# A change to a kernel

A Trainium2 kernel in raw Bass. Each change is traced through the code before it is run; then its result is given, and at the end why.

## The inputs

From the reference program:

~~~python
kernel_name = 'mk_adaln_ffn_d1_seqx_r8_3cc887'
~~~

The reference program's inputs, by name, type and shape:

~~~text
x: float32 [4, 256, 128]
cond_64: float32 [4, 64]
mask_BxS_bf1: bool [4, 256]
L0_cond_g_norm: float32 [128]
L0_cond_Wq: float32 [128, 1024]
L0_cond_Wkv: float32 [128, 128]
L0_cond_q_scale: float32 [64]
L0_cond_k_scale: float32 [64]
L0_cond_null_attn_bias: float32 [16]
L0_cond_w0: float32 [1, 128]
L0_cond_b0: float32 [128]
L0_cond_g0: float32 [128]
L0_cond_w1: float32 [128, 128]
L0_cond_b1: float32 [128]
L0_cond_g1: float32 [128]
L0_cond_w2: float32 [128, 16]
L0_cond_b2: float32 [16]
L0_cond_Wout: float32 [1024, 128]
L0_cond_g_out: float32 [128]
L0_ffn_n1_w: float32 [128]
L0_ffn_n2_w: float32 [128]
L0_ffn_wq: float32 [128, 128]
L0_ffn_wk: float32 [128, 128]
L0_ffn_wv: float32 [128, 128]
L0_ffn_wo: float32 [128, 128]
L0_ffn_qn_w: float32 [8]
L0_ffn_kn_w: float32 [8]
L0_ffn_gate_w: float32 [4, 128]
L0_ffn_e0_up: float32 [256, 128]
L0_ffn_e0_down: float32 [128, 256]
L0_ffn_e1_w1: float32 [256, 128]
L0_ffn_e1_w2: float32 [256, 128]
L0_ffn_e1_down: float32 [128, 256]
L0_ffn_e2_l1: float32 [256, 128]
L0_ffn_e2_l2: float32 [256, 256]
L0_ffn_e2_l3: float32 [256, 256]
L0_ffn_e2_l4: float32 [128, 256]
L0_ffn_e3_down: float32 [128, 128]
L0_ffn_e3_up: float32 [256, 128]
L0_ffn_e3_out: float32 [128, 256]
~~~

## The kernel

This version passes the check below. Parts that the changes do not touch are left out, as marked.

~~~python
from contextlib import ExitStack
import concourse.bass as bass
from concourse import mybir
F32 = mybir.dt.float32
BF16 = mybir.dt.bfloat16
U8 = mybir.dt.uint8
ALU = mybir.AluOpType
ACT = mybir.ActivationFunctionType
AX = mybir.AxisListType
P = 128
B, S, D = 4, 256, 128
T = S // P
H, DH = 16, 64
M = H // 2
HD = D // H
HID = 256
E = 4
SLOT = (0, 1, 0, 0, 1, 0)
PART_STEPS = 8
GROUPS = ((0, 2 * T, 0), (2 * T, T, 3072), (3 * T, T, 3072))
OFF = 32
DN = D - OFF
KEYS = S + 1
GT = 3 * P
EPS = 1.1920929e-07
FAR = 1e30
ROOM = 60.0
C_GN, C_N1, C_N2, C_QS, C_KS, C_NK, C_QN, C_KN = range(8)
R_GO, R_W0, R_B0, R_G0, R_B1, R_G1 = (D * i for i in range(6))
R_QS, R_KS, R_NV = (6 * D + DH * i for i in range(3))
R_QN, R_KN = 6 * D + 3 * DH, 6 * D + 3 * DH + HD
R_ALL = R_KN + HD
A_KK, A_V, A_W1, A_W2 = 0, P, P + DH, 2 * P + DH
A_Q = A_W2 + H
A_O = A_Q + H * DH
A_ALL = A_O + M * D
W_QKV = 0
W_O = W_QKV + 3 * D
W_G = W_O + DN
# ... lines 40 to 47 left out
W_DN = W_U3 + HID
W_ALL = W_DN + E * 2 * DN
def adaln_ffn(nc, x_d, cols_d, rows_d, small_d, mask_d, wa_d, wb_d, out_d):
    with ExitStack() as ctx:
        def sb(name, shape, dt=F32):
            return ctx.enter_context(nc.sbuf_tensor(name, shape, dt))
        def ps(name, shape):
            return ctx.enter_context(nc.psum_tensor(name, shape, F32))
        def sem(name):
            return ctx.enter_context(nc.semaphore(name))
        table_d = nc.dram_tensor("bias_table", (H, GT), F32, kind="Internal").ap()
        qinv_d = nc.dram_tensor("q_inverse_norms", (B, P, S), F32, kind="Internal").ap()
        null_d = nc.dram_tensor("null_weights", (H, S), F32, kind="Internal").ap()
        zinv_d = nc.dram_tensor("softmax_inverse_sums", (B, P, S), F32, kind="Internal").ap()
# ... lines 62 to 73 left out
        later = sb("later", [P, P])
        minus_half = sb("minus_half", [P, B * T])
        ln_eps = sb("ln_eps", [P, B * T])
        rms_eps = sb("rms_eps", [P, 4])
# ... lines 78 to 107 left out
        ksq = sb("ksq", [P, KEYS])
        kmx = sb("kmx", [P, KEYS])
        ksr = sb("ksr", [P, KEYS])
        kin = sb("kin", [P, KEYS])
        keo = sb("keo", [P, B, 2, KEYS])
        qt = sb("qt", [P, B, M, S])
        qmx = sb("qmx", [P, S])
        qsr = sb("qsr", [P, S])
        spread = sb("spread", [P, M, S])
        vn = sb("vn", [P, B, 3, DH])
        kf = sb("kf", [P, 2, KEYS])
        vf = sb("vf", [P, 3, DH])
        ocm = sb("ocm", [P, 3, 4, 32])
        probs = sb("probs", [P, 6, 1024])
        pb = [probs[:, i] for i in range(6)]
        px = sb("px", [P, 2, M, 2])
        o_raw = sb("o_raw", [P, M, S])
        qsq = o_raw[:]
        on = sb("on", [P, M, S])
        xb = on[:, 0:B, :]
        xk = probs[:, 0:2, :].rearrange("p a c -> p (a c)")[:, 0:B * KEYS].rearrange("p (b j) -> p b j", b=B)
        zmx = sb("zmx", [P, S])
        zin = sb("zin", [P, S])
        yn = sb("yn", [P, T, D])
        x2 = sb("x2", [P, B * T, D])
        qin = x2[:].rearrange("p (b t) d -> p b (t d)", b=B)
        sq_x = scratch[:]
        sum_sq = sb("sum_sq", [P, 4])
        ve_rms = sb("ve_rms", [P, 4])
        rs_rms = sb("rs_rms", [P, 4])
        hT2 = sb("hT2", [P, 4 * D])
        s64 = sb("s64", [P, 4, 2 * H])
        v64 = sb("v64", [P, 4, 2 * H])
        r64 = sb("r64", [P, 4, 2 * H])
        i64 = sb("i64", [P, 4, 2 * H])
        qk_raw = sb("qk_raw", [P, 4, 2 * D])
        keys_space = keo[:].rearrange("p b e j -> p (b e j)")
        sq2 = keys_space[:, 0:4 * 2 * D].rearrange("p (t c) -> p t c", t=4)
        qkn = qt[:, 2].rearrange("p m i -> p (m i)").rearrange("p (w t c) -> p w t c", w=2, t=B * T)
        parts = sb("parts", [P, 2, T * H, DH // HD, HD], BF16)
        rest = sb("rest", [P, 3, T * H, HD])
        v2 = qt[:, 0].rearrange("p m i -> p (m i)")[:, B * S:2 * B * S].rearrange("p (b t h d) -> p b t h d", b=B, t=T, h=H)
        ident_bf = sb("ident_bf", [P, P], BF16)
        later_bf = sb("later_bf", [P, P], BF16)
        gain2 = sb("gain2", [P, HD])
        v2f = sb("v2f", [P, T, H, 32])
        o2s = keys_space[:, B * S:B * S + 1024].rearrange("p (g c) -> p g c", g=2)
        rz2 = sb("rz2", [P, T * 4, 4, 1])
        ao = sb("ao", [P, T, D])
        aoT = sb("aoT", [P, S])
        lg = sb("lg", [P, B * T, E])
        ga = [sb(f"ga{i}", [P, B * T, E]) for i in range(6)]
        g1 = [sb(f"g1_{i}", [P, B * T]) for i in range(4)]
        gc = [sb(f"gc{i}", [P, B * T, E, E]) for i in range(3)]
        tri = sb("tri", [P, E, E])
        qT2 = qt[:, 0].rearrange("p m i -> p (m i)").bitcast(BF16)[:, 0:M * S].rearrange("p (m i) -> p m i", m=M)
        kT2 = qt[:, 1].rearrange("p m i -> p (m i)").bitcast(BF16).rearrange("p (e m i) -> p e m i", e=2, m=M)
        xfT = keys_space[:, 0:B * S].rearrange("p (b i) -> p b i", b=B)
        h0 = o_raw[:, 0:2, :]
        h1 = o_raw[:, 2:4, :]
        h2a = o_raw[:, 4:6, :]
        h2b = o_raw[:, 6:8, :]
        h2c = on[:, 0:2, :]
        h3a = on[:, 2, :]
        h3b = on[:, 3:5, :]
        th1 = on[:, 5:7, :]
        si1 = spread[:, 0:2, :]
        banks = ps("banks", [P, 4096])
        sc = banks[:, 0:2048]
        oa = banks[:, 2048:3072]
        tm = banks[:, 3072:4096]
        turned_bf = banks[:].bitcast(BF16)[:, 2048:4096]
        zb = tm[:, 0:512]
        mb = tm[:, 512:1024]
        names = """ld_x ld_cols ld_rows ld_small ld_mask ld_wa ld_wb
            consts zeroed cleared mask_ready shifts pos_ready
            bias_dve bias_pool bias_var bias_rstd bias_tanh_in bias_tanh bias_turn_in bias_turned bias_hT bias_mm1 bias_mm2
            bias_top table_ready null_ready table_stored bias_loaded
            x_parts x_stat x_var x_rstd xc_ready xt_done xb_ready k_proj v_proj q_proj kr_ready ksq_ready kss_done
            q_raw qsq_ready qss_done kmax_ready ksqrt_ready qmax_ready qsqrt_ready qinv_ready qinv_stored
            qinv_spread q_done keo_done vn_done kin_ready
            kf_ready vf_ready ocm_ready qk_chunk qk_x exp_done px_exp px_ready mult_done pv_done z_done o_evac
            zmax_done zinv_ready zinv_stored zinv_spread on_ready y_done y_parts y_stat y_var y_rstd y_norm x2_done
            r_stat r_var r_rstd h2_ready h2_turned hT2_ready qkv_done raw_ready sq2_ready s64_ready r64_ready qkn_ready
            v2_done sq_x_ready p3_dve
            v2f_ready operands_zeroed part_done parts_ready parts_turned operands2_ready qk2_chunk exp2_done pv2_done o2_evac o2_turned ao_ready ao_turned
            aoT_ready wo_done x3_done p4_dve
            f_stat f_var f_rstd f_ready f_turned xfT_ready gate_done lg_ready gate_w xs_ready gates
            gate_exp res_part u_done u_act silu_a h1_ready down_done res_done stored""".split()
        s = {n: sem(n) for n in names}
        block = ctx.enter_context(nc.Block())
        def spread_from(dram, b, g, e):
            src = dram[b]
            return bass.AP(tensor=src.tensor, offset=src.offset + (2 * g + e) * S, ap=[[0, DH], [32 * S, 4], [1, S]])
        def nulls_in(e):
            return bass.AP(tensor=null_d.tensor, offset=e * S, ap=[[2 * S, 1], [2 * S, M], [1, S]])
        def tiles(a, b):
            return a[:, bass.ds(T * b, T)]
        def quarter(a, h):
            return a[:, 4 * h:4 * (h + 1)]
        def raw_of(a, i):
            n = GROUPS[i][1]
            return a[:, n * (i // 2):n * (i // 2 + 1)]
        def halves(a, n):
            return a.rearrange("p (a c) -> p a c", a=n)
        @block.sync
        def _(sp):
            sp.dma_start(x[:], x_d.rearrange("(n p) d -> p n d", p=P)).then_inc(s["ld_x"], 16)
            sp.dma_start(rows[:], bass.AP(tensor=rows_d.tensor, offset=0, ap=[[0, P], [1, R_ALL]])).then_inc(s["ld_rows"], 16)
            sp.dma_start(cols[:], cols_d).then_inc(s["ld_cols"], 16)
            sp.dma_start(small[:], small_d).then_inc(s["ld_small"], 16)
            sp.dma_start(wa[:], wa_d).then_inc(s["ld_wa"], 16)
            sp.dma_start(mask_u8[:], mask_d).then_inc(s["ld_mask"], 16)
            sp.dma_start(wb[:], wb_d).then_inc(s["ld_wb"], 16)
            def spread_queries(b):
                sp.wait_ge(s["qinv_ready"], b + 1)
                sp.dma_start(qinv_d[b], qin[:, b]).then_inc(s["qinv_stored"], 16)
                sp.wait_ge(s["qinv_stored"], 16 * (b + 1))
                if not isinstance(b, int):
                    sp.wait_ge(s["q_done"], b)
                for g in range(2):
                    for e in range(2):
                        sp.dma_start(spread[DH * e:DH * (e + 1), 4 * g:4 * g + 4], spread_from(qinv_d, b, g, e)).then_inc(s["qinv_spread"], 16)
# ... lines 231 to 264 left out
        def _(pool):
            n = [0]
            def step(ins):
                n[0] += 1
                ins.then_inc(s["zeroed"], 1)
                pool.wait_ge(s["zeroed"], n[0])
            pool.iota(pos[:], pattern=[[P, T]], base=0, channel_multiplier=1,
                      allow_small_or_imprecise_dtypes=True).then_inc(s["pos_ready"], 1)
            for buf, value in ((minus_half, -0.5), (ln_eps, 1e-5), (ident, 0.0), (later, 0.0), (last_row, 0.0), (sum_rows, 0.0),
                               (tri, 1.0), (half_ones, 0.5), (rms_eps, EPS * D)):
                pool.memset(buf[:], value)
# ... lines 276 to 279 left out
                               pattern=[[1, P]], channel_multiplier=-1)
            pool.memset(last_row[:, P - 1:P], 1.0)
            for k in range(4):
                pool.memset(sum_rows[:, k, k:k + 1], 1.0)
            pool.affine_select(out=tri[:], in_=tri[:], compare_op=ALU.is_ge, fill=0.0, base=-1,
                               pattern=[[1, E], [-1, E]], channel_multiplier=0).then_inc(s["consts"], 1)
            def rstd(var, eps, ve_, out, ready, done, count, base):
                pool.wait_ge(ready, base + 1)
                pool.tensor_tensor(ve_, var, eps[:, 0:var.shape[1]], ALU.add).then_inc(count, 1)
                pool.wait_ge(count, base + 1)
                pool.tensor_tensor(out, ve_, minus_half[:, 0:var.shape[1]], ALU.pow).then_inc(done, 1)
            pool.wait_ge(s["consts"], 1)
            rstd(mv_x[:, :, 1], ln_eps, ve_x[:], rs_x[:], s["x_stat"], s["x_rstd"], s["x_var"], 0)
            rstd(bmv[:, :, 1], ln_eps, bve[:], brs[:], s["bias_var"], s["bias_rstd"], s["bias_pool"], 0)
            for buf in (vn, px, table, ebx, zeros, keo, v2f):
                pool.memset(buf[:], 0.0)
            pool.tensor_copy(ident_bf[:], ident[:])
            pool.tensor_copy(later_bf[:], later[:]).then_inc(s["cleared"], 1)
            rstd(bmv[:, :, 1], ln_eps, bve[:], brs[:], s["bias_var"], s["bias_rstd"], s["bias_pool"], 1)
            def queries(b):
                pool.wait_ge(s["qinv_spread"], 64 * (b + 1))
                pool.tensor_tensor(qt[:, b], qt[:, b], spread[:], ALU.mult).then_inc(s["q_done"], 1)
            def operands(b):
                pool.wait_ge(s["keo_done"], 2 * (b + 1))
                pool.wait_ge(s["vn_done"], T)
                pool.wait_ge(s["mask_ready"], 1)
                pool.wait_ge(s["qk_chunk"], 6 * b)
                pool.wait_ge(s["qk_x"], b)
                pool.tensor_copy(kf[:], keo[:, b]).then_inc(s["kf_ready"], 1)
                pool.wait_ge(s["z_done"], 2 * b)
                pool.tensor_copy(vf[:], vn[:, b])
                pool.tensor_tensor(ocm[:], sum_rows[:, None, :, :].to_broadcast([P, 3, 4, 32]),
                                   mask[:, b, :, None, None].to_broadcast([P, 3, 4, 32]), ALU.mult).then_inc(s["vf_ready"], 1)
            def normalised(b):
                pool.wait_ge(s["zinv_spread"], 64 * (b + 1))
                pool.wait_ge(s["o_evac"], 2 * (b + 1))
                pool.wait_ge(s["y_done"], b)
                pool.tensor_tensor(on[:], o_raw[:], spread[:], ALU.mult).then_inc(s["on_ready"], 1)
                rstd(mv[:, :, 1], ln_eps, ve[:], rs[:], s["y_stat"], s["y_rstd"], s["y_var"], b)
            pool.memset(parts[:], 0.0)
            queries(0)
            operands(0)
            with pool.Fori(1, B - 1) as b:
                queries(b)
            operands(1)
            queries(B - 1)
            normalised(0)
            operands(2)
            normalised(1)
            def group_rstd(i):
                n = GROUPS[i][1]
                rstd(sum_sq[:, 0:n], rms_eps, ve_rms[:, 0:n], rs_rms[:, 0:n], s["r_stat"], s["r_rstd"], s["r_var"], i)
            def values2_in_place(b):
                pool.wait_ge(s["pv2_done"], 2 * b)
                pool.tensor_copy(v2f[:, :, :, 0:HD], v2[:, b]).then_inc(s["v2f_ready"], 1)
            operands(B - 1)
            group_rstd(0)
            pool.wait_ge(s["qk_chunk"], 6 * (B - 1))
            pool.memset(qt[:, 1], 0.0).then_inc(s["operands_zeroed"], 1)
            normalised(B - 2)
            group_rstd(1)
            pool.wait_ge(s["v2_done"], 1)
            values2_in_place(0)
            normalised(B - 1)
            group_rstd(2)
            pool.wait_ge(s["v2_done"], 3)
            with pool.Fori(1, B) as b:
                values2_in_place(b)
            for h in range(2):
                rstd(sum_sq[:], rms_eps, ve_rms[:], rs_rms[:], s["f_stat"], s["f_rstd"], s["f_var"], h)
                pool.wait_ge(s["x3_done"], 2 * (h + 1))
                pool.tensor_tensor(quarter(x, h), quarter(x, h), quarter(x2, h), ALU.add).then_inc(s["xs_ready"], 1)
        @block.scalar
        def _(act):
            nc_ = nc.scalar
            def bias_tanh(layer):
                act.wait_ge(s["bias_tanh_in"], layer + 1)
                nc_.activation(ht, hb, ACT.Tanh, scale=0.5).then_inc(s["bias_tanh"], 1)
            def bias_table():
                act.wait_ge(s["bias_top"], 1)
                nc_.activation(table[:, P - 1:P - 1 + S], mb[0:H, S:2 * S], ACT.Exp, bias=top[:, 3:4]).then_inc(s["table_ready"], 1)
                nc_.activation(null_row[:], zeros[0:H, :], ACT.Exp, bias=top[:, 0:1]).then_inc(s["null_ready"], 1)
            def norms(b):
                def queries(g):
                    act.wait_ge(s["q_proj"], 2 * b + g + 1)
                    nc_.activation(qsq[:, 4 * g:4 * g + 4], halves(sc[:, 1024 * g:1024 * (g + 1)], 4), ACT.Square).then_inc(s["qsq_ready"], 1)
                    nc_.copy(qt[:, b, 4 * g:4 * g + 4], halves(sc[:, 1024 * g:1024 * (g + 1)], 4)).then_inc(s["q_raw"], 1)
                queries(0)
                act.wait_ge(s["k_proj"], b + 1)
                nc_.activation(ksq[:, 0:P - 1], oa[:, 0:P - 1], ACT.Square)
                nc_.activation(ksq[:, P:KEYS], oa[:, P:KEYS], ACT.Square).then_inc(s["ksq_ready"], 1)
                act.wait_ge(s["keo_done"], 2 * b)
                nc_.copy(kr[:, 0:P - 1], oa[:, 0:P - 1])
                nc_.copy(kr[:, P:KEYS], oa[:, P:KEYS]).then_inc(s["kr_ready"], 1)
                queries(1)
                if isinstance(b, int):
                    bias_table()
                    nc_.preload_act_table(ACT.Sqrt)
                act.wait_ge(s["kmax_ready"], b + 1)
                nc_.activation(ksr[:], kmx[:], ACT.Sqrt).then_inc(s["ksqrt_ready"], 1)
                act.wait_ge(s["qmax_ready"], b + 1)
                nc_.activation(qsr[:], qmx[:], ACT.Sqrt).then_inc(s["qsqrt_ready"], 1)
            bias_tanh(0)
            act.wait_ge(s["ld_cols"], 16)
            nc_.copy(kr[:, P - 1:P], cols[:, C_NK:C_NK + 1])
            nc_.activation(ksq[:, P - 1:P], cols[:, C_NK:C_NK + 1], ACT.Square)
            bias_tanh(1)
            norms(0)
            nc_.preload_act_table(ACT.Sqrt)
            with act.Fori(1, B) as b:
                norms(b)
            act.wait_ge(s["shifts"], 1)
            nc_.preload_act_table(ACT.Exp)
            def group_read(i):
                first, n, at = GROUPS[i]
                act.wait_ge(s["qkv_done"], i + 1)
                group = halves(banks[:, at:at + 512 * n], n)
                nc_.copy(raw_of(qk_raw, i), group[:, :, 0:2 * D]).then_inc(s["raw_ready"], 1)
                nc_.copy(v2[:, first // T:(first + n) // T].rearrange("p b t h d -> p (b t) (h d)"), group[:, :, 2 * D:3 * D]).then_inc(s["v2_done"], 1)
                act.wait_ge(s["raw_ready"], i + 1)
                nc_.activation(raw_of(sq2, i), raw_of(qk_raw, i), ACT.Square).then_inc(s["sq2_ready"], 1)
            def group_roots(i):
                n = GROUPS[i][1]
                act.wait_ge(s["s64_ready"], i + 1)
                nc_.activation(r64[:, 0:n], v64[:, 0:n], ACT.Sqrt).then_inc(s["r64_ready"], 1)
                nc_.preload_act_table(ACT.Exp)
            def exps(b, last=False):
                def chunk(c):
                    act.wait_ge(s["qk_chunk"], 6 * b + c + 1)
                    if not (isinstance(b, int) and b == 0):
                        act.wait_ge(s["z_done"], 2 * b - 1 + c // 3)
                    nc_.activation(pb[c], sc[:, 1024 * (c % 2):1024 * (c % 2 + 1)], ACT.Exp,
                                   bias=shift1[:, 3:4]).then_inc(s["exp_done"], 1)
                def evacuate(g):
                    act.wait_ge(s["pv_done"], 2 * b + g + 1)
                    act.wait_ge(s["on_ready"], b)
                    nc_.copy(o_raw[:, 4 * g:4 * g + 4], halves(oa, 4)).then_inc(s["o_evac"], 1)
                chunk(0)
                chunk(1)
                act.wait_ge(s["qk_x"], b + 1)
                nc_.activation(px[0:2], mb[0:2, 0:32].rearrange("p (e m q) -> p e m q", e=2, m=M), ACT.Exp,
                               bias=shift1[0:2, 3:4]).then_inc(s["px_exp"], 1)
                chunk(2)
                chunk(3)
                chunk(4)
                evacuate(0)
                chunk(5)
                if last:
                    group_read(0)
                    group_roots(0)
                evacuate(1)
            exps(0)
            with act.Fori(1, B - 1) as b:
                exps(b)
            exps(B - 1, True)
            def chunk2(b, c):
                act.wait_ge(s["qk2_chunk"], 6 * b + c + 1)
                if not (isinstance(b, int) and b == 0):
                    act.wait_ge(s["pv2_done"], 2 * b - 1 + c // 3)
                nc_.activation(pb[c], sc[:, 1024 * SLOT[c]:1024 * (SLOT[c] + 1)], ACT.Exp, bias=shift2[:, 3:4]).then_inc(s["exp2_done"], 1)
            def evacuate2(b, g):
                act.wait_ge(s["pv2_done"], 2 * b + g + 1)
                act.wait_ge(s["o2_turned"], b)
                nc_.copy(o2s[:, g], oa[:, 512 * g:512 * (g + 1)]).then_inc(s["o2_evac"], 1)
            def turned(b):
                act.wait_ge(s["ao_turned"], b + 1)
                nc_.copy(aoT[:], tm[:, 0:S]).then_inc(s["aoT_ready"], 1)
            def second_group(b, group=None):
                chunk2(b, 3)
                if group:
                    group_read(group)
                chunk2(b, 4)
                evacuate2(b, 0)
                chunk2(b, 5)
                evacuate2(b, 1)
                if group:
                    group_roots(group)
            for c in range(3):
                chunk2(0, c)
            second_group(0, 1)
            group_read(2)
            group_roots(2)
            with act.Fori(1, B) as b:
                for c in range(3):
                    chunk2(b, c)
                turned(b - 1)
                second_group(b)
            def unit(b, n, out, func=ACT.Gelu, scale=1.0, width=512):
                act.wait_ge(s["u_done"], 8 * b + n + 1)
                src = sc[:, 512 * (n % 4):512 * (n % 4) + width]
                nc_.activation(out, src if width < 512 else halves(src, 2), func, scale=scale).then_inc(s["u_act"], 1)
            def first_units(b):
                unit(b, 0, h2a)
                unit(b, 1, h3a, width=S)
                act.wait_ge(s["down_done"], 2 * b)
                unit(b, 2, h0)
                unit(b, 3, h2b)
            def last_units(b):
                unit(b, 4, th1, ACT.Tanh, 0.5)
                unit(b, 6, h3b)
                unit(b, 7, h2c)
            nc_.preload_act_table(ACT.Gelu)
            first_units(0)
            turned(B - 1)
            last_units(0)
            act.wait_ge(s["gates"], 7)
            nc_.activation(ga[2][:], lg[:], ACT.Exp).then_inc(s["gate_exp"], 1)
            nc_.preload_act_table(ACT.Gelu)
            with act.Fori(1, B) as b:
                first_units(b)
                last_units(b)
        @block.vector
        def _(dve):
            v = nc.vector
            n = [0]
            def step(ins):
                n[0] += 1
                ins.then_inc(s["bias_dve"], 1)
                dve.wait_ge(s["bias_dve"], n[0])
            def row(r, width=D):
                return rows[:, r:r + width]
# ... lines 501 to 504 left out
            def bias_stats():
                for t in range(T):
                    last = v.bn_stats(bst[:, t], hb[:, t])
                step(last)
                for t in range(T):
                    last = v.bn_aggr(bmv[:, t], bst[:, t])
                last.then_inc(s["bias_var"], 1)
            def bias_norm(layer, gain):
                dve.wait_ge(s["bias_rstd"], layer + 1)
                for t in range(T):
                    last = v.tensor_scalar(hb[:, t], hb[:, t], bmv[:, t, 0:1], brs[:, t:t + 1], ALU.subtract, ALU.mult)
                step(last)
                v.tensor_tensor(hb, hb, row(gain)[:, None, :].to_broadcast([P, T, D]), ALU.mult).then_inc(s["bias_tanh_in"], 1)
            def bias_silu(layer):
                dve.wait_ge(s["bias_tanh"], layer + 1)
                v.scalar_tensor_tensor(hb, ht, 1.0, hb, ALU.add, ALU.mult).then_inc(s["bias_turn_in"], 1)
            def bias_transposed(layer):
                dve.wait_ge(s["bias_turned"], layer + 1)
                v.tensor_scalar(hT[:], mb[:, 0:S], 0.5, None, ALU.mult).then_inc(s["bias_hT"], 1)
            def transposed(h):
                dve.wait_ge(s["xt_done"], h + 1)
                gain = cols[:, C_GN:C_GN + 1]
                src = halves(sc[:, 512 * h:512 * (h + 1)], T)
                dst = xk[:, T * h:T * (h + 1)]
                v.tensor_scalar(xb[:, T * h:T * (h + 1)], src, gain, None, ALU.mult)
                v.tensor_scalar(dst[:, :, 0:P - 1], src[:, :, P - 2::-1], gain, None, ALU.mult)
                v.tensor_scalar(dst[:, :, P:S], src[:, :, S - 2:P - 2:-1], gain, None, ALU.mult)
                v.tensor_scalar(dst[:, :, S:KEYS], src[:, :, S - 1:S], gain, None, ALU.mult).then_inc(s["xb_ready"], 1)
            def values(h):
                dve.wait_ge(s["v_proj"], h + 1)
                for i in range(T):
                    b, at = T * h + i, 512 * h + 3 * DH * i
                    v.tensor_tensor(vn[:, b, 0:2], halves(oa[:, at:at + 2 * DH], 2), mask[:, b, 0:2, None].to_broadcast([P, 2, DH]), ALU.mult)
                    last = v.tensor_tensor(vn[0:2, b, 2:3], oa[0:2, None, at + 2 * DH:at + 3 * DH], mask[0:2, b, 2:3, None].to_broadcast([2, 1, DH]),
                                           ALU.mult)
                last.then_inc(s["vn_done"], 1)
# ... lines 541 to 564 left out
            dve.wait_ge(s["bias_mm1"], 1)
            step(v.tensor_tensor(hb, halves(zb[:, 0:S], T), row(R_B1)[:, None, :].to_broadcast([P, T, D]), ALU.add))
            bias_stats()
            dve.wait_ge(s["ld_mask"], 16)
# ... lines 569 to 584 left out
            def inverses(b):
# ... lines 586 to 589 left out
                dve.wait_ge(s["ksqrt_ready"], b + 1)
                v.reciprocal(kin[:], ksr[:]).then_inc(s["kin_ready"], 1)
                dve.wait_ge(s["consts"], 1)
                dve.wait_ge(s["qsqrt_ready"], b + 1)
                v.reciprocal(qin[:, b], qsr[:]).then_inc(s["qinv_ready"], 1)
                dve.wait_ge(s["kr_ready"], b + 1)
                dve.wait_ge(s["kin_ready"], b + 1)
# ... lines 597 to 603 left out
            step(v.tensor_tensor(top[:, 1:2], small[:, 1:2], small[:, 0:1], ALU.subtract))
            step(v.tensor_tensor(top[:, 2:3], top[:, 0:1], top[:, 1:2], ALU.max))
            v.tensor_scalar(top[:, 3:4], top[:, 2:3], -1.0, None, ALU.mult)
            v.tensor_tensor(top[:, 0:1], top[:, 1:2], top[:, 2:3], ALU.subtract).then_inc(s["bias_top"], 1)
            with dve.Fori(0, B) as b:
                inverses(b)
            dve.wait_ge(s["bias_loaded"], 16 * 10)
            n_sq = [0]
            def square_sums(first, n, stat):
                part = x2[:, first:first + n]
                v.tensor_tensor(sq_x[:, 0:n], part, part, ALU.mult).then_inc(s["sq_x_ready"], 1)
                n_sq[0] += 1
                dve.wait_ge(s["sq_x_ready"], n_sq[0])
                v.tensor_reduce(sum_sq[:, 0:n, None], sq_x[:, 0:n], AX.X, ALU.add).then_inc(stat, 1)
            def over_rms(first, n, ready):
                v.tensor_tensor(xc[:, first:first + n], x2[:, first:first + n], rs_rms[:, 0:n, None].to_broadcast([P, n, D]),
                                ALU.mult).then_inc(ready, 1)
            def group_sums(i):
                first, n, _ = GROUPS[i]
                dve.wait_ge(s["x2_done"], (first + n) // T)
                square_sums(first, n, s["r_stat"])
            def group_scaled(i):
                first, n, _ = GROUPS[i]
                dve.wait_ge(s["r_rstd"], i + 1)
                over_rms(first, n, s["h2_ready"])
            def group_gain(i):
                n = GROUPS[i][1]
                dve.wait_ge(s["h2_turned"], i + 1)
                v.tensor_scalar(hT2[:, 0:D * n], (zb if i else mb)[:, 0:D * n], cols[:, C_N1:C_N1 + 1], D ** 0.5, ALU.mult, ALU.mult).then_inc(s["hT2_ready"], 1)
            def group_head_sums(i):
                n = GROUPS[i][1]
                dve.wait_ge(s["sq2_ready"], i + 1)
                v.tensor_reduce(s64[:, 0:n], raw_of(sq2, i).rearrange("p t (h d) -> p t h d", d=HD), AX.X, ALU.add).then_inc(s["p3_dve"], 1)
                dve.wait_ge(s["p3_dve"], 2 * i + 1)
                v.tensor_scalar(v64[:, 0:n], s64[:, 0:n], 1.0 / HD, EPS, ALU.mult, ALU.add).then_inc(s["s64_ready"], 1)
            def group_normalised(i):
                first, n, _ = GROUPS[i]
                dve.wait_ge(s["r64_ready"], i + 1)
                v.reciprocal(i64[:, 0:n], r64[:, 0:n]).then_inc(s["p3_dve"], 1)
                dve.wait_ge(s["p3_dve"], 2 * i + 2)
                for w in range(2):
                    last = v.tensor_tensor(qkn[:, w, first:first + n].rearrange("p t (h d) -> p t h d", d=HD),
                                           raw_of(qk_raw, i)[:, :, D * w:D * (w + 1)].rearrange("p t (h d) -> p t h d", d=HD),
                                           i64[:, 0:n, H * w:H * (w + 1), None].to_broadcast([P, n, H, HD]), ALU.mult)
                last.then_inc(s["qkn_ready"], 1)
                dve.wait_ge(s["qkn_ready"], i + 1)
            def weigh(b, tail, last=False):
                def chunk(c):
                    g, k = divmod(c, 3)
                    dve.wait_ge(s["exp_done"], 6 * b + c + 1)
                    if k < 2:
                        p, w = pb[c].rearrange("p (e m i) -> p e m i", e=2, m=2), eb0[:, :, 4 * g + 2 * k:4 * g + 2 * k + 2]
                    else:
                        p, w = pb[c].rearrange("p (e m i) -> p e m i", e=2, m=4), eb1[:, :, 4 * g:4 * g + 4]
                    v.tensor_tensor(p, p, w, ALU.mult).then_inc(s["mult_done"], 1)
                chunk(0)
                chunk(1)
                dve.wait_ge(s["px_exp"], b + 1)
                v.tensor_tensor(px[0:2], px[0:2], ebx[:], ALU.mult).then_inc(s["px_ready"], 1)
                if last:
                    group_sums(0)
                chunk(2)
                if last:
                    group_scaled(0)
                chunk(3)
                chunk(4)
                if last:
                    group_gain(0)
                chunk(5)
                if last:
                    group_head_sums(0)
                if last:
                    group_normalised(0)
                    split(0)
                elif tail:
                    norm_y(b - 1)
# ... lines 680 to 682 left out
                dve.wait_ge(s["zinv_stored"], 16 * b)
                v.reciprocal(zin[:], zmx[:]).then_inc(s["zinv_ready"], 1)
            def norm_y(b):
                dve.wait_ge(s["y_done"], b + 1)
                for t in range(T):
                    last = v.bn_stats(st[:, t], mb[:, S + D * t:S + D * (t + 1)])
                last.then_inc(s["y_parts"], 1)
                dve.wait_ge(s["consts"], 1)
                dve.wait_ge(s["y_parts"], b + 1)
                for t in range(T):
                    last = v.bn_aggr(mv[:, t], st[:, t])
                last.then_inc(s["y_stat"], 1)
                dve.wait_ge(s["y_rstd"], b + 1)
                for t in range(T):
                    last = v.tensor_scalar(yn[:, t], mb[:, S + D * t:S + D * (t + 1)], mv[:, t, 0:1], rs[:, t:t + 1], ALU.subtract, ALU.mult)
                last.then_inc(s["y_norm"], 1)
                dve.wait_ge(s["y_norm"], b + 1)
                v.tensor_tensor(tiles(x2, b), yn[:], row(R_GO)[:, None, :].to_broadcast([P, T, D]), ALU.mult).then_inc(s["x2_done"], 1)
            v.memset(v2f[:, :, :, HD:HD + 1], 1.0).then_inc(s["p4_dve"], 1)
            def split(b):
                q, k = (tiles(qkn[:, w], b).rearrange("p t (h d) -> p (t h) d", d=HD) for w in range(2))
                kg, pq, pk = rest[:, 0], parts[:, 0], parts[:, 1]
                n = [0]
                def part(ins):
                    ins.then_inc(s["part_done"], 1)
                    n[0] += 1
                    return n[0]
                def after(i):
                    dve.wait_ge(s["part_done"], PART_STEPS * b + i)
                def times(a, n):
                    return a[:, :, None, :].to_broadcast([P, T * H, n, HD])
                dve.wait_ge(s["parts_turned"], 2 * b)
                k_scaled = part(v.tensor_tensor(kg, k, gain2[:, None, :].to_broadcast([P, T * H, HD]), ALU.mult))
                q1 = part(v.tensor_copy(pq[:, :, 0:3], times(q, 3)))
                after(k_scaled)
                k1 = part(v.tensor_copy(pk[:, :, 2:5], times(kg, 3)))
                after(q1)
                q_less_1 = part(v.tensor_tensor(rest[:, 1], q, pq[:, :, 0], ALU.subtract))
                after(k1)
                k_less_1 = part(v.tensor_tensor(rest[:, 2], kg, pk[:, :, 2], ALU.subtract))
                after(q_less_1)
                q2 = part(v.tensor_copy(pq[:, :, 3:6:2], times(rest[:, 1], 2)))
                after(k_less_1)
                k2 = part(v.tensor_copy(pk[:, :, 1:6:4], times(rest[:, 2], 2)))
                after(q2)
                part(v.tensor_tensor(pq[:, :, 4], rest[:, 1], pq[:, :, 3], ALU.subtract))
                after(k2)
                v.tensor_tensor(pk[:, :, 0], rest[:, 2], pk[:, :, 1], ALU.subtract).then_inc(s["parts_ready"], 1)
                assert n[0] == PART_STEPS
            weigh(0, False)
            with dve.Fori(1, B - 1) as b:
                weigh(b, True)
            weigh(B - 1, True, True)
            def operands_out(b, g):
                dve.wait_ge(s["parts_turned"], 2 * b + g + 1)
                v.tensor_copy(qT2[:, 4 * g:4 * g + 4], halves(turned_bf[:, 0:1024], 4))
                for e in range(2):
                    r = slice(DH * e, DH * (e + 1))
                    last = v.tensor_copy(kT2[r, e, 4 * g:4 * g + 4], halves(turned_bf[r, 1024:2048], 4))
                last.then_inc(s["operands2_ready"], 1)
            def weighted_outputs(b):
                dve.wait_ge(s["o2_turned"], b + 1)
                view = tm.rearrange("p (n r k) -> p n r k", n=2 * 4, r=4)
                v.reciprocal(rz2[:], view[:, :, :, HD:HD + 1]).then_inc(s["p4_dve"], 1)
                dve.wait_ge(s["p4_dve"], b + 2)
                v.tensor_tensor(ao[:].rearrange("p t (g r d) -> p (t g) r d", g=4, r=4), view[:, :, :, 0:HD],
                                rz2[:].to_broadcast([P, 2 * 4, 4, HD]), ALU.mult).then_inc(s["ao_ready"], 1)
            def add_attention(b):
                dve.wait_ge(s["wo_done"], b + 1)
                v.tensor_tensor(tiles(x2, b)[:, :, OFF:D], tiles(x2, b)[:, :, OFF:D],
                                halves(tm[:, 512:512 + T * DN], T), ALU.add).then_inc(s["x3_done"], 1)
            dve.wait_ge(s["operands_zeroed"], 1)
            operands_out(0, 0)
            operands_out(0, 1)
            split(1)
            norm_y(B - 2)
            group_sums(1)
            operands_out(1, 0)
            group_scaled(1)
            group_gain(1)
            norm_y(B - 1)
            group_sums(2)
            operands_out(1, 1)
            group_scaled(2)
            group_head_sums(1)
            group_gain(2)
            group_normalised(1)
            split(2)
            group_head_sums(2)
            group_normalised(2)
            for b in range(1, B - 1):
                weighted_outputs(b - 1)
                operands_out(b + 1, 0)
                add_attention(b - 1)
                operands_out(b + 1, 1)
                if b + 2 < B:
                    split(b + 2)
            weighted_outputs(B - 2)
            add_attention(B - 2)
            def gate_inputs(h, turned, logits):
                dve.wait_ge(s["x3_done"], 2 * h + 2)
                square_sums(4 * h, 4, s["f_stat"])
                dve.wait_ge(s["f_rstd"], h + 1)
                over_rms(4 * h, 4, s["f_ready"])
                dve.wait_ge(s["f_turned"], h + 1)
                v.tensor_scalar(xfT[:, 2 * h:2 * h + 2], halves(turned, 2), cols[:, C_N2:C_N2 + 1], D ** 0.5, ALU.mult, ALU.mult).then_inc(s["xfT_ready"], 1)
                dve.wait_ge(s["gate_done"], h + 1)
                v.tensor_copy(quarter(lg, h), halves(logits, 4)).then_inc(s["lg_ready"], 1)
            def silu_expert(b):
                dve.wait_ge(s["u_act"], 7 * b + 5)
                v.scalar_tensor_tensor(si1, th1, 1.0, halves(sc[:, 0:512], 2), ALU.add, ALU.mult).then_inc(s["silu_a"], 1)
                dve.wait_ge(s["silu_a"], b + 1)
                dve.wait_ge(s["u_done"], 8 * b + 6)
                dve.wait_ge(s["down_done"], 2 * b)
                v.tensor_tensor(h1, si1, halves(sc[:, 512:1024], 2), ALU.mult).then_inc(s["h1_ready"], 1)
            gate_inputs(0, sc[:, 0:512], oa[:, 512:512 + 4 * E])
            weighted_outputs(B - 1)
            silu_expert(0)
# ... lines 801 to 803 left out
            def gate(ins):
                m[0] += 1
                ins.then_inc(s["gates"], 1)
                dve.wait_ge(s["gates"], m[0])
            NT = B * T
# ... lines 809 to 814 left out
            gate(v.tensor_reduce(g1[0][:], clean[:], AX.X, ALU.max))
            gate(v.tensor_tensor(num[:], clean[:], g1[0][:, :, None].to_broadcast([P, NT, E]), ALU.subtract))
            gate(v.tensor_copy(lg[:], num[:]))
            dve.wait_ge(s["gate_exp"], 1)
            gate(v.tensor_reduce(g1[1][:], prob[:], AX.X, ALU.add))
            gate(v.reciprocal(g1[2][:], g1[1][:]))
            gate(v.tensor_tensor(sel[:], prob[:], g1[2][:, :, None].to_broadcast([P, NT, E]), ALU.mult))
            mine = sel[:, :, :, None].to_broadcast([P, NT, E, E])
            other = sel[:, :, None, :].to_broadcast([P, NT, E, E])
            before = tri[:, None, :, :].to_broadcast([P, NT, E, E])
            gate(v.tensor_tensor(gc[0][:], other, mine, ALU.is_gt))
            gate(v.tensor_tensor(gc[1][:], other, mine, ALU.is_equal))
# ... lines 827 to 831 left out
            gate(v.tensor_scalar(g1[1][:], g1[0][:], 1e-8, None, ALU.add))
            gate(v.reciprocal(g1[2][:], g1[1][:]))
            gate(v.tensor_tensor(wts[:], clean[:], g1[2][:, :, None].to_broadcast([P, NT, E]), ALU.mult))
            gate(v.tensor_scalar(wts[:, :, 1:2], wts[:, :, 1:2], 0.5, None, ALU.mult))
            def add_experts(b):
                for t in range(T):
                    dve.wait_ge(s["down_done"], 2 * b + t + 1)
                    for i in range(E):
                        dst = x[:, T * b + t, OFF:D]
                        last = v.scalar_tensor_tensor(dst, oa[:, 512 * t + DN * i:512 * t + DN * (i + 1)],
                                                      wts[:, T * b + t, i:i + 1], dst, ALU.mult, ALU.add)
                        last.then_inc(s["res_part"], 1)
                        dve.wait_ge(s["res_part"], 8 * b + 4 * t + i + 1)
                v.tensor_copy(g1[3][:, 0:1], g1[0][:, 0:1]).then_inc(s["res_done"], 1)
# ... lines 846 to 851 left out
        def _(pe):
            mm, turn = nc.tensor.matmul, nc.tensor.transpose
            def bias_turn(layer):
                pe.wait_ge(s["bias_turn_in"], layer + 1)
                for t in range(T):
                    last = turn(mb[:, D * t:D * (t + 1)], hb[:, t], ident[:])
                last.then_inc(s["bias_turned"], 1)
            def values_of(h):
                pe.wait_ge(s["xb_ready"], h + 1)
                wv = wa[:, A_V:A_V + DH]
                for i in range(T):
                    xkb, at = xk[:, T * h + i], 512 * h + 3 * DH * i
                    mm(oa[:, at:at + DH], xkb[:, 0:P], wv, start=True, stop=False)
                    mm(oa[:, at:at + DH], last_row[:], rows[0:1, R_NV:R_NV + DH], start=False, stop=True)
                    mm(oa[:, at + DH:at + 2 * DH], xkb[:, P:2 * P], wv, start=True, stop=True)
                    last = mm(oa[0:2, at + 2 * DH:at + 3 * DH], xkb[:, S - 1:KEYS], wv, start=True, stop=True)
                last.then_inc(s["v_proj"], 1)
# ... lines 869 to 884 left out
                def queries(g):
                    if not (isinstance(b, int) and b == 0):
                        pe.wait_ge(s["q_raw"], 2 * b - 1 + g)
                    for m in range(4 * g, 4 * g + 4):
                        last = mm(sc[:, S * m:S * (m + 1)], wa[:, A_Q + P * m:A_Q + P * (m + 1)], xb[:, b], start=True, stop=True)
                    last.then_inc(s["q_proj"], 1)
                def query_sums(g):
                    pe.wait_ge(s["qsq_ready"], 2 * b + g + 1)
                    for r in range(4):
                        last = mm(zb[32 * r:32 * (r + 1), 0:S], pair_rows[:, g], qsq[:, 4 * g + r], start=(g == 0), stop=(g == 1))
                    last.then_inc(s["qss_done"], 1)
# ... lines 896 to 926 left out
            def extra_scores(b):
                if not (isinstance(b, int) and b < 2):
                    pe.wait_ge(s["y_norm"], b - 1)
                for e in range(2):
                    last = mm(mb[0:2, 16 * e:16 * (e + 1)].rearrange("p (m q) -> p m q", q=2), kf[:, e, S - 1:KEYS],
                              qt[:, b, :, P - 1:S:P], start=True, stop=True)
                last.then_inc(s["qk_x"], 1)
# ... lines 934 to 969 left out
            def out_product(b):
                pe.wait_ge(s["on_ready"], b + 1)
                for t in range(T):
                    for m in range(M):
                        last = mm(mb[:, S + D * t:S + D * (t + 1)], on[:, m, P * t:P * (t + 1)],
                                  wa[:, A_O + D * m:A_O + D * (m + 1)], start=(m == 0), stop=(m == M - 1))
                last.then_inc(s["y_done"], 1)
            def turn2(i):
                first, n, _ = GROUPS[i]
                pe.wait_ge(s["h2_ready"], i + 1)
                for t in range(n):
                    last = turn((zb if i else mb)[:, D * t:D * (t + 1)], xc[:, first + t], ident[:])
                last.then_inc(s["h2_turned"], 1)
            def project2(i):
                _, n, at = GROUPS[i]
                pe.wait_ge(s["hT2_ready"], i + 1)
                for t in range(n):
                    last = mm(banks[:, at + 512 * t:at + 512 * t + 3 * D], hT2[:, P * t:P * (t + 1)], wb[:, W_QKV:W_QKV + 3 * D], start=True, stop=True)
                last.then_inc(s["qkv_done"], 1)
            def attend(b, tail, last=False):
                pe.wait_ge(s["q_done"], b + 1)
# ... lines 991 to 1029 left out
            def scores2(b, c, following=True):
# ... lines 1031 to 1052 left out
                for j in range(2):
                    bank = halves(sc[:, at + 512 * j:at + 512 * (j + 1)], n // 2)
                    last = mm(bank[:, :, 0:P], ident_bf[:], later_bf[:, None, :].to_broadcast([P, n // 2, P]), start=False, stop=True,
                              skip_group_check=True)
                last.then_inc(s["qk2_chunk"], 1)
# ... lines 1058 to 1074 left out
            def turn_outputs(b):
                pe.wait_ge(s["v2_done"], 3)
                pe.wait_ge(s["o2_evac"], 2 * (b + 1))
                if not (isinstance(b, int) and b == 0):
                    pe.wait_ge(s["x3_done"], b)
                for t in range(T):
                    for k in range(4):
                        last = turn(tm[:, 512 * t + P * k:512 * t + P * (k + 1)], o2s[:, k // 2, S * (k % 2) + P * t:S * (k % 2) + P * (t + 1)], ident[:])
                last.then_inc(s["o2_turned"], 1)
            def turn_back(b):
                pe.wait_ge(s["ao_ready"], b + 1)
                for t in range(T):
                    last = turn(tm[:, P * t:P * (t + 1)], ao[:, t], ident[:])
                last.then_inc(s["ao_turned"], 1)
            def out_product2(b):
                pe.wait_ge(s["aoT_ready"], b + 1)
                for t in range(T):
                    last = mm(tm[:, 512 + DN * t:512 + DN * (t + 1)], aoT[:, P * t:P * (t + 1)], wb[:, W_O:W_O + DN], start=True, stop=True)
                last.then_inc(s["wo_done"], 1)
# ... lines 1094 to 1128 left out
            def gate(h, turned, logits):
                pe.wait_ge(s["f_ready"], h + 1)
                for t in range(4):
                    last = turn(turned[:, D * t:D * (t + 1)], xc[:, 4 * h + t], ident[:])
                last.then_inc(s["f_turned"], 1)
                pe.wait_ge(s["xfT_ready"], h + 1)
                for t in range(4):
                    last = mm(logits[:, E * t:E * (t + 1)], xfT[:, 2 * h + t // 2, P * (t % 2):P * (t % 2 + 1)], wb[:, W_G:W_G + E],
                              start=True, stop=True)
                last.then_inc(s["gate_done"], 1)
            def layer(n, w, src, outs=2):
                chunks = len(src)
                for o in range(outs):
                    for i, part in enumerate(src):
                        last = mm(sc[:, 512 * (n % 4) + S * o:512 * (n % 4) + S * (o + 1)],
                                  wb[:, w + HID * i + P * o:w + HID * i + P * (o + 1)], part, start=(i == 0), stop=(i == chunks - 1))
                last.then_inc(s["u_done"], 1)
            def first_layers(b):
                xin = [xfT[:, b]]
                pe.wait_ge(s["silu_a"], b)
                layer(0, W_L1, xin)
                pe.wait_ge(s["h1_ready"], b)
                layer(1, W_D3, xin, 1)
                pe.wait_ge(s["u_act"], 7 * b)
                layer(2, W_E0, xin)
                pe.wait_ge(s["u_act"], 7 * b + 1)
                layer(3, W_L2, [h2a[:, 0], h2a[:, 1]])
            def last_layers(b):
                xin = [xfT[:, b]]
                layer(4, W_E11, xin)
                pe.wait_ge(s["u_act"], 7 * b + 2)
                layer(5, W_E12, xin)
                pe.wait_ge(s["u_act"], 7 * b + 3)
                layer(6, W_U3, [h3a])
                pe.wait_ge(s["u_act"], 7 * b + 4)
                layer(7, W_L3, [h2b[:, 0], h2b[:, 1]])
            def down(b):
                pe.wait_ge(s["h1_ready"], b + 1)
                pe.wait_ge(s["u_act"], 7 * b + 7)
                pe.wait_ge(s["res_done"], b)
                for t in range(T):
                    for i, h in enumerate((h0, h1, h2c, h3b)):
                        for k in range(2):
                            w = W_DN + (2 * i + k) * DN
                            last = mm(oa[:, 512 * t + DN * i:512 * t + DN * (i + 1)], h[:, k, P * t:P * (t + 1)], wb[:, w:w + DN],
                                      start=(k == 0), stop=(k == 1))
                    last.then_inc(s["down_done"], 1)
# ... lines 1176 to 1191 left out
def kernel(**a):
# ... lines 1193 to 1199 left out
    def chunks(w):
        return np.concatenate([w[i:i + P] for i in range(0, w.shape[0], P)], axis=1)
    cols = np.stack([c["g_norm"], f["n1_w"], f["n2_w"], np.tile(c["q_scale"], 2), np.tile(c["k_scale"], 2),
                     np.tile(cond[0], 2), np.tile(f["qn_w"], H), np.tile(f["kn_w"], H)], axis=1)
# ... lines 1204 to 1222 left out
    ins = [nc.dram_tensor(k, v.shape, mybir.dt.from_np(v.dtype), kind="ExternalInput").ap() for k, v in arrays.items()]
    out = nc.dram_tensor("out", (B * S, D), F32, kind="ExternalOutput").ap()
# ... lines 1225 to 1228 left out
~~~

## The check

Each version is built for the chip and then run in the instruction-level simulator with its race detector on. The run must end, and the outputs must be finite and agree with the reference within bounds. A version can fail by a data race, a semaphore race, a deadlock, NaN or inf, wrong values, a read of memory that it has not written, or a refusal by the build. The simulator fills memory that was never written with NaN and refuses most reads of bytes that still belong to an earlier tile.

## Change 1, to the kernel above

~~~diff
--- before.py
+++ after.py
@@ -138,7 +138,6 @@
         hT2 = sb("hT2", [P, 4 * D])
         s64 = sb("s64", [P, 4, 2 * H])
         v64 = sb("v64", [P, 4, 2 * H])
-        r64 = sb("r64", [P, 4, 2 * H])
         i64 = sb("i64", [P, 4, 2 * H])
         qk_raw = sb("qk_raw", [P, 4, 2 * D])
         keys_space = keo[:].rearrange("p b e j -> p (b e j)")
@@ -188,7 +187,7 @@
             qinv_spread q_done keo_done vn_done kin_ready
             kf_ready vf_ready ocm_ready qk_chunk qk_x exp_done px_exp px_ready mult_done pv_done z_done o_evac
             zmax_done zinv_ready zinv_stored zinv_spread on_ready y_done y_parts y_stat y_var y_rstd y_norm x2_done
-            r_stat r_var r_rstd h2_ready h2_turned hT2_ready qkv_done raw_ready sq2_ready s64_ready r64_ready qkn_ready
+            r_stat r_var r_rstd h2_ready h2_turned hT2_ready qkv_done raw_ready sq2_ready s64_ready i64_ready qkn_ready
             v2_done sq_x_ready p3_dve
             v2f_ready operands_zeroed part_done parts_ready parts_turned operands2_ready qk2_chunk exp2_done pv2_done o2_evac o2_turned ao_ready ao_turned
             aoT_ready wo_done x3_done p4_dve
@@ -310,12 +309,16 @@
                 pool.tensor_copy(vf[:], vn[:, b])
                 pool.tensor_tensor(ocm[:], sum_rows[:, None, :, :].to_broadcast([P, 3, 4, 32]),
                                    mask[:, b, :, None, None].to_broadcast([P, 3, 4, 32]), ALU.mult).then_inc(s["vf_ready"], 1)
-            def normalised(b):
+            def multiplied(b):
                 pool.wait_ge(s["zinv_spread"], 64 * (b + 1))
                 pool.wait_ge(s["o_evac"], 2 * (b + 1))
                 pool.wait_ge(s["y_done"], b)
                 pool.tensor_tensor(on[:], o_raw[:], spread[:], ALU.mult).then_inc(s["on_ready"], 1)
+            def rstd_of_y(b):
                 rstd(mv[:, :, 1], ln_eps, ve[:], rs[:], s["y_stat"], s["y_rstd"], s["y_var"], b)
+            def normalised(b):
+                multiplied(b)
+                rstd_of_y(b)
             pool.memset(parts[:], 0.0)
             queries(0)
             operands(0)
@@ -329,6 +332,10 @@
             def group_rstd(i):
                 n = GROUPS[i][1]
                 rstd(sum_sq[:, 0:n], rms_eps, ve_rms[:, 0:n], rs_rms[:, 0:n], s["r_stat"], s["r_rstd"], s["r_var"], i)
+            def group_inverses(i):
+                n = GROUPS[i][1]
+                pool.wait_ge(s["s64_ready"], i + 1)
+                pool.tensor_tensor(i64[:, 0:n], v64[:, 0:n], minus_half[:, 0:1, None].to_broadcast([P, n, 2 * H]), ALU.pow).then_inc(s["i64_ready"], 1)
             def values2_in_place(b):
                 pool.wait_ge(s["pv2_done"], 2 * b)
                 pool.tensor_copy(v2f[:, :, :, 0:HD], v2[:, b]).then_inc(s["v2f_ready"], 1)
@@ -336,12 +343,16 @@
             group_rstd(0)
             pool.wait_ge(s["qk_chunk"], 6 * (B - 1))
             pool.memset(qt[:, 1], 0.0).then_inc(s["operands_zeroed"], 1)
-            normalised(B - 2)
+            multiplied(B - 2)
+            group_inverses(0)
+            rstd_of_y(B - 2)
             group_rstd(1)
             pool.wait_ge(s["v2_done"], 1)
             values2_in_place(0)
             normalised(B - 1)
+            group_inverses(1)
             group_rstd(2)
+            group_inverses(2)
             pool.wait_ge(s["v2_done"], 3)
             with pool.Fori(1, B) as b:
                 values2_in_place(b)
@@ -398,11 +409,6 @@
                 nc_.copy(v2[:, first // T:(first + n) // T].rearrange("p b t h d -> p (b t) (h d)"), group[:, :, 2 * D:3 * D]).then_inc(s["v2_done"], 1)
                 act.wait_ge(s["raw_ready"], i + 1)
                 nc_.activation(raw_of(sq2, i), raw_of(qk_raw, i), ACT.Square).then_inc(s["sq2_ready"], 1)
-            def group_roots(i):
-                n = GROUPS[i][1]
-                act.wait_ge(s["s64_ready"], i + 1)
-                nc_.activation(r64[:, 0:n], v64[:, 0:n], ACT.Sqrt).then_inc(s["r64_ready"], 1)
-                nc_.preload_act_table(ACT.Exp)
             def exps(b, last=False):
                 def chunk(c):
                     act.wait_ge(s["qk_chunk"], 6 * b + c + 1)
@@ -426,7 +432,6 @@
                 chunk(5)
                 if last:
                     group_read(0)
-                    group_roots(0)
                 evacuate(1)
             exps(0)
             with act.Fori(1, B - 1) as b:
@@ -452,13 +457,10 @@
                 evacuate2(b, 0)
                 chunk2(b, 5)
                 evacuate2(b, 1)
-                if group:
-                    group_roots(group)
             for c in range(3):
                 chunk2(0, c)
             second_group(0, 1)
             group_read(2)
-            group_roots(2)
             with act.Fori(1, B) as b:
                 for c in range(3):
                     chunk2(b, c)
@@ -634,13 +636,11 @@
                 n = GROUPS[i][1]
                 dve.wait_ge(s["sq2_ready"], i + 1)
                 v.tensor_reduce(s64[:, 0:n], raw_of(sq2, i).rearrange("p t (h d) -> p t h d", d=HD), AX.X, ALU.add).then_inc(s["p3_dve"], 1)
-                dve.wait_ge(s["p3_dve"], 2 * i + 1)
+                dve.wait_ge(s["p3_dve"], i + 1)
                 v.tensor_scalar(v64[:, 0:n], s64[:, 0:n], 1.0 / HD, EPS, ALU.mult, ALU.add).then_inc(s["s64_ready"], 1)
             def group_normalised(i):
                 first, n, _ = GROUPS[i]
-                dve.wait_ge(s["r64_ready"], i + 1)
-                v.reciprocal(i64[:, 0:n], r64[:, 0:n]).then_inc(s["p3_dve"], 1)
-                dve.wait_ge(s["p3_dve"], 2 * i + 2)
+                dve.wait_ge(s["i64_ready"], i + 1)
                 for w in range(2):
                     last = v.tensor_tensor(qkn[:, w, first:first + n].rearrange("p t (h d) -> p t h d", d=HD),
                                            raw_of(qk_raw, i)[:, :, D * w:D * (w + 1)].rearrange("p t (h d) -> p t h d", d=HD),
@@ -754,17 +754,17 @@
             dve.wait_ge(s["operands_zeroed"], 1)
             operands_out(0, 0)
             operands_out(0, 1)
-            split(1)
             norm_y(B - 2)
             group_sums(1)
+            split(1)
+            group_scaled(1)
             operands_out(1, 0)
-            group_scaled(1)
             group_gain(1)
+            group_head_sums(1)
             norm_y(B - 1)
             group_sums(2)
             operands_out(1, 1)
             group_scaled(2)
-            group_head_sums(1)
             group_gain(2)
             group_normalised(1)
             split(2)
~~~

### Trace

1. The diff, in order.
- `r64` is dropped. The semaphore `r64_ready` becomes `i64_ready`.
- Pool: `normalised` is split into `multiplied` and `rstd_of_y`.
- Pool: new `group_inverses(i)` reads `v64` and `minus_half` and writes `i64`.
- Pool: the three `group_inverses` calls are placed after `multiplied(B - 2)`, after `normalised(B - 1)` and after `group_rstd(2)`.
- ACT: `group_roots` and its three calls go, with the wait on `s64_ready` and the Sqrt and Exp table work.
- DVE: `p3_dve` now counts one per group, and the reciprocal is gone.
- DVE tail: `split(1)` moves behind `group_sums(1)`, `group_scaled(1)` goes ahead of `operands_out(1, 0)`, and `group_head_sums(1)` goes ahead of `norm_y(B - 1)`.

2. Is the new operand legal? `v64[:, 0:n]` and `i64[:, 0:n]` are [128, n, 32] float32, with n = 4, 2, 2. `minus_half[:, 0:1, None]` is [128, 1, 1] broadcast to the same shape. All three are in SBUF, so the Trainium skill's ban on GpSimd touching PSUM is not met. Pool already runs `ALU.pow` with `minus_half` in `rstd`. `minus_half` is set by Pool's memset, and the `consts` wait precedes. Values: v64 = sum/8 + EPS is positive, and its power -0.5 equals the old 1/sqrt.

3. Counts of `p3_dve`: the reduce of group i increments once, so the totals are 1, 2, 3, and the wait is `i + 1`. The only other user was the removed reciprocal. `s64_ready` reaches 1, 2, 3 from DVE and Pool alone waits for it. `i64_ready` reaches 1, 2, 3 from Pool and DVE alone waits.

4. Can `v64` or `i64` be overwritten early? `v64` for group 1 is written in `group_head_sums(1)`, after `group_normalised(0)` waited for `i64_ready` 1, so Pool has read group 0. Pool writes `i64` for group 1 after `s64_ready` 2, which follows DVE's wait on `qkn_ready` 1. Group 2: `group_normalised(1)` precedes `group_head_sums(2)`, so the same chain holds with 2 and 3.

5. What did ACT's removed waits protect? `group_read(1)` writes `qk_raw[:, 0:2]` and `sq2[:, 0:2]`, which group 0 read as 0:4. It waits for `qkv_done` 2, hence `hT2_ready` 2, hence `group_gain(1)`, which DVE issues after the `qkn_ready` 1 wait. Both group 0 reads are finished by then. `group_read(2)` writes slots 2:4 behind `qkv_done` 3 and `group_gain(2)`. Group 1 reads only 0:2, so those are disjoint.

6. `chunk2(0, c)` writes `pb[c]` with no wait on earlier readers. It still follows `evacuate(1)`, which waits for `pv_done` 8, and it waits for `qk2_chunk`, raised by later PE matmuls. By the Trainium skill's TensorE page, matmuls complete in program order, so earlier products over `probs` are finished.

7. Activation tables: after the `Exp` preload ACT ran Square and copies for group 0 with that table already. With no Sqrt left in this stretch, Exp stays active until the Gelu preload. The two removed Exp preloads had only undone the Sqrt.

8. Does `group_normalised(0)` hang? It needs `i64_ready` 1. Pool first passes `multiplied(2)`: `zinv_spread` 192, `o_evac` 6, `y_done` 2. Those come from trips b = 2 and lower: `norm_y(1)` runs in `weigh(2, True)`, so `y_done` 2 has been met. Pool then needs `s64_ready` 1, given by `group_head_sums(0)` just before. `rstd_of_y(2)` needs `norm_y(2)`, which DVE runs only after `weigh(3)`. It stands behind `group_inverses(0)`, so no cycle forms. That is what the split of `normalised` is for.

9. Later Pool order against DVE. Pool: y_stat 3, r_stat 2, v2_done 1, v2f, `multiplied(3)`, y_stat 4, s64_ready 2, r_stat 3, s64_ready 3. DVE supplies: y_stat 3 (`norm_y(2)`), r_stat 2, s64_ready 2, y_stat 4, r_stat 3, then waits r_rstd 3, then i64_ready 2, then s64_ready 3. `s64_ready` 2 arrives before `y_stat` 4 and simply stays up. Each DVE wait is served by a Pool step whose inputs are already raised.

10. `split(1)` after `norm_y(2)`: DVE now needs `y_done` 3 before it raises `parts_ready` 2. This hangs only if PE waits for `parts_ready` 2 before `out_product(2)`. `out_product(2)` needs `on_ready` 3, which Pool raises before `group_inverses(0)`, during the last `weigh`. PE's order there is in left-out lines. The printed lines show no such cycle.

11. `group_head_sums(1)` before `norm_y(3)`: it needs `sq2_ready` 2, so ACT's `chunk2(0, 3)` and `group_read(1)`, so `qkv_done` 2. `project2(1)` writes columns 3072:3456 and 3584:3968; the second range is `mb[:, 0:384]`, overlapping the y area `mb[:, 256:512]`. If PE ran `out_product(3)` before `project2(1)`, the projection would have to wait for `y_norm` 4 and DVE would hang. With `project2(1)` first, `out_product(3)` waits for the group read and the new order is free. The printed `project2` waits only for `hT2_ready`, and the old DVE order put `group_gain(1)` directly before `norm_y(B - 1)`, which fits projection first. The calling order is left out, so this stays open without evidence of a cycle.

12. `operands_out(1, 0)` after `group_scaled(1)`: r_rstd 2 needs only r_stat 2 and `rstd_of_y(2)`, both already supplied. `sum_sq` and `rs_rms` are rewritten for group 2 only after `group_scaled(1)` passed r_rstd 2 and was followed in order by r_stat 3. `chunk2(0, 3)` needs the second-half operands of trip 0, copied before `norm_y(2)`. `split(1)` still has `parts_turned` 2 and its own `part_done` numbers 8 + i.

13. Weighing: buffers and counts close. The riskiest new access is Pool's read of `v64` and write of `i64`, closed by `pool.wait_ge(s["s64_ready"], i + 1)` and `dve.wait_ge(s["i64_ready"], i + 1)`. The remaining risk is a hang from PE's unprinted order around `project2(1)` and `out_product(3)`, ahead of any race. The forecast is a pass.

Verdict before the run: it passes the check (chance of passing: 77 in 100).

### Result

The version passed the check.

## Why change 1 passed

A near version deadlocked:

~~~text
DeadlockException: Deadlock detected!
simulate(): machine quiescent with 52 timeline(s) still parked — deadlock:
  core 0 I-1948: parked on SemWait { wait: SyncWait { sync_type: semaphore, id: 198, ant_name: Some("parts_ready"), wait_mode: sem_ge_imm, wait_value: Some(1), wait_reg: None }, receive_overhead_ns: 29 }
  core 0 I-2607: parked on SemW
~~~

From that version to this one:

~~~diff
--- before.py
+++ after.py
@@ -310,10 +310,14 @@
                 pool.tensor_tensor(ocm[:], sum_rows[:, None, :, :].to_broadcast([P, 3, 4, 32]),
                                    mask[:, b, :, None, None].to_broadcast([P, 3, 4, 32]), ALU.mult).then_inc(s["vf_ready"], 1)
-            def normalised(b):
+            def multiplied(b):
                 pool.wait_ge(s["zinv_spread"], 64 * (b + 1))
                 pool.wait_ge(s["o_evac"], 2 * (b + 1))
                 pool.wait_ge(s["y_done"], b)
                 pool.tensor_tensor(on[:], o_raw[:], spread[:], ALU.mult).then_inc(s["on_ready"], 1)
+            def rstd_of_y(b):
                 rstd(mv[:, :, 1], ln_eps, ve[:], rs[:], s["y_stat"], s["y_rstd"], s["y_var"], b)
+            def normalised(b):
+                multiplied(b)
+                rstd_of_y(b)
             pool.memset(parts[:], 0.0)
             queries(0)
@@ -340,6 +344,7 @@
             pool.wait_ge(s["qk_chunk"], 6 * (B - 1))
             pool.memset(qt[:, 1], 0.0).then_inc(s["operands_zeroed"], 1)
-            normalised(B - 2)
+            multiplied(B - 2)
             group_inverses(0)
+            rstd_of_y(B - 2)
             group_rstd(1)
             pool.wait_ge(s["v2_done"], 1)
~~~

The easiest break is Pool's place for `group_inverses(0)`. In the last `weigh`, DVE runs `group_head_sums(0)`, then `group_normalised(0)`, which now stops at `dve.wait_ge(s["i64_ready"], i + 1)`. Only afterwards come `split(0)` and, after `operands_out(0, 1)`, `norm_y(B - 2)`.

In the near version Pool ran the whole of `normalised(B - 2)` first. Its `rstd` waits for `y_stat` 3, which only `norm_y(2)` raises. Pool therefore waited for DVE's `norm_y(2)`, while DVE waited for the inverse behind Pool's wait. `split(0)` was never issued, so `parts_ready` stayed at 0. That matches the message, a wait for `parts_ready` at value 1; the message does not name the Pool and DVE pair, so the cycle is read from the code.

Here Pool runs `multiplied(B - 2)`, `group_inverses(0)`, `rstd_of_y(B - 2)`. The first needs `zinv_spread` 192, `o_evac` 6 and `y_done` 2, and none of these depends on `norm_y(2)`. The inverse then needs `s64_ready` 1, already raised before DVE stops. The deciding rule comes from the code: a wait holds back everything later in its engine's stream, so the inverse must precede the `y_stat` 3 wait.

In the kernel before the change ACT's `group_roots(0)` and DVE's own reciprocal served this step, so Pool's wait held nothing DVE needed before `norm_y(2)`.

On a chip. No chip run of this version is shown, and a pass in the simulator leaves that open.

The trace in hindsight. The forecast was right. Step 8 decided it: it put the `y_stat` 3 wait behind `group_inverses(0)` and named that as the purpose of the split, which the near version's deadlock bears out. Step 7 has a false count: "The two removed Exp preloads". `group_roots` was called for groups 0, 1 and 2, so three preloads go; its conclusion stands. Steps 10 and 11 rested on PE's left-out calling order, step 11 partly on a guess from DVE's old order. The pass settles both for the simulator: neither the later `split(1)` nor the earlier `group_head_sums(1)` closes a cycle.

To carry over. When a step moves to another engine, list the waits ahead of it in that engine's stream, and check that none needs something the step's consumer issues only after receiving the result.
